# A change to a kernel

A Trainium2 kernel in Tile for eight cores. Each change is traced through the code before it is run; then its result is given, and at the end why.

## The inputs

From the reference program:

~~~python
kernel_name = 'mk_cond_seq_d1_seqx_r4_96e6b1'
~~~

The reference program's inputs, by name, type and shape, before any split over the cores:

~~~text
x: bfloat16 [8, 512, 256]
cond_1024: bfloat16 [8, 256]
L0_cond_Wc: bfloat16 [256, 1536]
L0_cond_bc: bfloat16 [1536]
L0_cond_Wq: bfloat16 [256, 256]
L0_cond_bq: bfloat16 [256]
L0_cond_Wk: bfloat16 [256, 256]
L0_cond_bk: bfloat16 [256]
L0_cond_Wv: bfloat16 [256, 256]
L0_cond_bv: bfloat16 [256]
L0_cond_Wo: bfloat16 [256, 256]
L0_cond_bo: bfloat16 [256]
L0_cond_W1: bfloat16 [256, 1024]
L0_cond_b1: bfloat16 [1024]
L0_cond_W2: bfloat16 [1024, 256]
L0_cond_b2: bfloat16 [256]
~~~

## The kernel

This version passes the check below.

~~~python
import concourse.bass as bass
import concourse.tile as tile
from concourse import mybir
from concourse.libnrt import (
    PhysicalAddress,
    get_dma_mask_from_physical,
    logical_to_physical_core_id,
)
from concourse.masks import make_identity
F32 = mybir.dt.float32
BF16 = mybir.dt.bfloat16
ALU = mybir.AluOpType
ACTF = mybir.ActivationFunctionType
ET = mybir.EngineType
PSUM = bass.MemoryType.PSUM
CORES = ("core_a", "core_b", "hbm")
EPS = 1e-5
def input_shard_spec():
    return {"x": (CORES, None, None), "cond_1024": (CORES, None)}
CHUNKS = ((0, 256), (256, 128), (384, 128))
I32 = mybir.dt.int32
def kernel(tc, ins, outs):
    nc = tc.nc
    out = outs[0]
    x, cond = ins["x"], ins["cond_1024"]
    Wc, bc = ins["L0_cond_Wc"], ins["L0_cond_bc"]
    Wq, bq = ins["L0_cond_Wq"], ins["L0_cond_bq"]
    Wk, bk = ins["L0_cond_Wk"], ins["L0_cond_bk"]
    Wv, bv = ins["L0_cond_Wv"], ins["L0_cond_bv"]
    Wo, bo = ins["L0_cond_Wo"], ins["L0_cond_bo"]
    W1, b1 = ins["L0_cond_W1"], ins["L0_cond_b1"]
    W2, b2 = ins["L0_cond_W2"], ins["L0_cond_b2"]
    with (
        tc.sbuf_pool(name="p", bufs=1) as P,
        tc.sbuf_pool(name="w", bufs=2) as W,
        tc.sbuf_pool(name="wt", bufs=14) as WTP,
        tc.tile_pool(name="ps_s", bufs=3, space=PSUM) as PS,
        tc.tile_pool(name="ps_y", bufs=1, space=PSUM) as PY,
        tc.tile_pool(name="ps_m", bufs=1, space=PSUM) as PM,
    ):
        RC = P.tile([2, 128], BF16, name="RC")
        RB = P.tile([20, 128], BF16, name="RB")
        RQ = P.tile([8, 4, 32], BF16, name="RQ")
        xs = P.tile([128, 4, 256], BF16, name="xs")
        xv = x[0].rearrange("(t p) h -> p t h", p=128)
        wc = P.tile([128, 2, 1536], BF16, name="wc")
        wcv = Wc[:, :].rearrange("(a p) n -> p a n", p=128)
        wq = P.tile([128, 2, 256], BF16, name="wq")
        wk = P.tile([128, 2, 256], BF16, name="wk")
        wv = P.tile([128, 2, 256], BF16, name="wv")
        wo = P.tile([128, 2, 256], BF16, name="wo")
        w1 = P.tile([128, 2, 1024], BF16, name="w1")
        w2 = P.tile([128, 8, 256], BF16, name="w2")
        bvb = P.tile([128, 256], BF16, name="bvb")
        bob = P.tile([128, 256], BF16, name="bob")
        b2b = P.tile([128, 256], BF16, name="b2b")
        bcg = P.tile([128, 2, 256], BF16, name="bcg")
        b1r = P.tile([128, 1024], BF16, name="b1r")
        R1 = P.tile([8, 128], BF16, name="R1")
        def half(w):
            return w[:, :].rearrange("(a p) n -> p a n", p=128)
        nc.gpsimd.memset(RQ[:], 0.0)
        nc.sync.dma_start(out=xs[:, 0:2, :], in_=xv[:, 0:2, :])
        nc.scalar.dma_start(out=RC[:, :], in_=cond[:, :].rearrange("o (r k) -> (o r) k", k=128))
        nc.sync.dma_start(out=xs[:, 2:4, :], in_=xv[:, 2:4, :])
        nc.scalar.dma_start(out=wc[:, :, 0:512], in_=wcv[:, :, 0:512])
        nc.gpsimd.dma_start(out=RB[0:12, :], in_=bc[:].rearrange("(r k) -> r k", k=128))
        nc.gpsimd.dma_start(out=RQ[0:4, :, 0:16], in_=bq[:].rearrange("(g j c) -> g j c", g=4, j=4))
        nc.gpsimd.dma_start(out=RQ[4:8, :, 0:16], in_=bk[:].rearrange("(g j c) -> g j c", g=4, j=4))
        ident = P.tile([128, 128], BF16, name="ident")
        make_identity(nc, ident[:])
        mhalf = P.tile([128, 4], F32, name="mhalf")
        nc.gpsimd.memset(mhalf[:], -0.5)
        nc.sync.dma_start(out=wq[:], in_=half(Wq))
        nc.scalar.dma_start(out=wk[:], in_=half(Wk))
        nc.sync.dma_start(out=wv[:], in_=half(Wv))
        ob = P.tile([128, 4, 256], BF16, name="ob")
        sched = tc.manual_schedule(engines={ET.PE, ET.Activation, ET.DVE})
        sched.__enter__()
        wtile = P.tile([128, 512], BF16, name="wtile")
        nc.vector.memset(wtile[:], 0.0)
        dum = P.tile([128, 1], F32, name="dum")
        nc.vector.memset(dum[:], 0.0)
        nc.scalar.activation(dum[:], dum[:], ACTF.Tanh)
        def warm(n, pool=PM, tag="m"):
            wp = pool.tile([128, 512], F32, name="warm", tag=tag)
            for _ in range(n):
                nc.tensor.matmul(wp[:], lhsT=wtile[:, 0:128], rhs=wtile[:], start=True, stop=True, skip_group_check=True)
        warm(9)
        wqp = P.tile([128, 2, 16, 32], BF16, name="wqp")
        wkp = P.tile([128, 2, 16, 32], BF16, name="wkp")
        nc.vector.memset(wqp[:], 0.0)
        nc.vector.memset(wkp[:], 0.0)
        va = P.tile([128, 4, 16, 17], BF16, name="va")
        nc.vector.memset(va[:, :, :, 16:17], 1.0)
        ones = P.tile([128, 128], BF16, name="ones")
        nc.vector.memset(ones[:], 1.0)
        cols = P.tile([128, 32], F32, name="cols")
        th = P.tile([128, 2], F32, name="th")
        sg = P.tile([128, 2], F32, name="sg")
        sil = P.tile([128, 2], BF16, name="sil")
        modc = P.tile([128, 8], F32, name="modc")
        st = P.tile([128, 4, 6], F32, name="st")
        mv = P.tile([128, 4, 2], F32, name="mv")
        rs = P.tile([128, 4], F32, name="rs")
        ve = P.tile([128, 4], F32, name="ve")
        xn = P.tile([128, 4, 256], BF16, name="xn")
        qT = P.tile([128, 4, 512], BF16, name="qT")
        kT = P.tile([128, 4, 512], BF16, name="kT")
        QB, KB, B1 = 14, 18, 22
        def stats(t):
            nc.vector.bn_stats(st[:, t, :], xs[:, t, :])
            nc.vector.bn_aggr(mv[:, t, :], st[:, t, :])
        def power(t):
            sl = slice(t, t + 2)
            nc.vector.tensor_scalar_add(ve[:, sl], mv[:, sl, 1], EPS)
            nc.gpsimd.tensor_tensor(rs[:, sl], ve[:, sl], mhalf[:, sl], ALU.pow)
        def normalize(t):
            nc.vector.tensor_scalar(
                xn[:, t, :], xs[:, t, :], mv[:, t, 0:1], rs[:, t : t + 1], ALU.subtract, ALU.mult
            )
        def mods(base, j0):
            mp = PM.tile([128, 512], F32, name="mod_ps", tag="m")
            for j in range(4):
                for a in range(2):
                    nc.tensor.matmul(
                        mp[:, j : j + 1],
                        lhsT=wc[:, a, (j0 + j) * 128 : (j0 + j + 1) * 128],
                        rhs=sil[:, a : a + 1],
                        start=(a == 0),
                        stop=(a == 1),
                    )
            nc.vector.tensor_add(modc[:, base : base + 4], mp[:, 0:4], cols[:, 2 + j0 : 6 + j0])
            nc.vector.tensor_scalar_add(modc[:, base + 2 : base + 4], modc[:, base + 2 : base + 4], 1.0)
        ct_ps = PY.tile([128, 512], BF16, name="ct_ps", tag="y")
        nc.tensor.transpose(ct_ps[:, 0:2], RC[:], ident[0:2, 0:2])
        nc.vector.tensor_copy(cols[:, 0:2], ct_ps[:, 0:2])
        nc.scalar.activation(th[:], cols[:, 0:2], ACTF.Tanh, scale=0.5)
        stats(0)
        nc.vector.tensor_scalar(sg[:], th[:], 0.5, 0.5, ALU.mult, ALU.add)
        nc.vector.tensor_mul(sil[:], sg[:], cols[:, 0:2])
        stats(1)
        power(0)
        nc.tensor.transpose(ct_ps[:, 2:14], RB[0:12, :], ident[0:12, 0:12])
        nc.tensor.transpose(ct_ps[:, 14:22], RQ[:].rearrange("g j c -> g (j c)"), ident[0:8, 0:8])
        stats(2)
        stats(3)
        power(2)
        nc.vector.tensor_copy(cols[:, 2:22], ct_ps[:, 2:22])
        mods(0, 0)
        normalize(0)
        normalize(1)
        normalize(2)
        normalize(3)
        for dst, src in ((wqp, wq), (wkp, wk)):
            nc.scalar.copy(dst[:, :, :, 0:16], src[:].rearrange("p a (h c) -> p a h c", c=16))
        xmT = P.tile([128, 2, 512], BF16, name="xmT")
        warm(3)
        tp = PS.tile([128, 2, 2, 512], BF16, name="xt_ps", tag="s")
        for t in range(4):
            for a in range(2):
                nc.tensor.transpose(
                    tp[:, a, 0, t * 128 : (t + 1) * 128], xn[:, t, a * 128 : (a + 1) * 128], ident[:]
                )
        nc.vector.tensor_scalar(xmT[:, 0, :], tp[:, 0, 0, :], modc[:, 2:3], modc[:, 0:1], ALU.mult, ALU.add)
        nc.scalar.activation(xmT[:, 1, :], tp[:, 1, 0, :], ACTF.Identity, scale=modc[:, 3:4], bias=modc[:, 1:2])
        def proj_mm(pp, w, g):
            for a in range(2):
                nc.tensor.matmul(
                    pp,
                    lhsT=w[:, a, 4 * g : 4 * g + 4, :].rearrange("p h c -> p (h c)"),
                    rhs=xmT[:, a, :],
                    start=(a == 0),
                    stop=(a == 1),
                )
        def proj(g, w, dst, cb):
            pp = PM.tile([128, 512], F32, name="qk_ps", tag="m")
            proj_mm(pp[:], w, g)
            nc.vector.tensor_scalar_add(dst[:, g, :], pp[:], cols[:, cb + g : cb + g + 1])
        def projq(g):
            proj(g, wqp, qT, QB)
        def projk(g):
            proj(g, wkp, kT, KB)
        pp = PS.tile([128, 2, 512], F32, name="qk0_ps", tag="s")
        proj_mm(pp[:, 0, :], wqp, 0)
        proj_mm(pp[:, 1, :], wkp, 0)
        nc.vector.tensor_scalar_add(qT[:, 0, :], pp[:, 0, :], cols[:, QB : QB + 1])
        nc.scalar.activation(kT[:, 0, :], pp[:, 1, :], ACTF.Identity, bias=cols[:, KB : KB + 1])
        def vproj(k0):
            vp = PM.tile([128, 2, 256], F32, name="v_ps", tag="m")
            for i in range(2):
                kt = k0 + i
                for a in range(2):
                    nc.tensor.matmul(
                        vp[:, i, :],
                        lhsT=xmT[:, a, kt * 128 : (kt + 1) * 128],
                        rhs=wv[:, a, :],
                        start=(a == 0),
                        stop=(a == 1),
                    )
            for i in range(2):
                nc.vector.tensor_add(
                    va[:, k0 + i, :, 0:16],
                    vp[:, i, :].rearrange("p (h c) -> p h c", c=16),
                    bvb[:].rearrange("p (h c) -> p h c", c=16),
                )
        ys = P.tile([128, 4, 256], BF16, name="ys")
        yT = P.tile([128, 2, 512], BF16, name="yT")
        pairs = [(c, g, kp) for c, (q0, n) in enumerate(CHUNKS) for g in range(4) for kp in range(n // 128)]
        wts = {}
        def scores(p):
            c, g, kp = pairs[p]
            q0, n = CHUNKS[c]
            nk = 512 // n
            sp = [PS.tile([128, 2, nk, n], F32, name="s_ps", tag="s") for _ in range(2)]
            for kk in range(nk):
                kt = kp * nk + kk
                for j in range(4):
                    nc.tensor.matmul(
                        sp[j // 2][:, j % 2, kk, :],
                        lhsT=kT[32 * j : 32 * j + 32, g, kt * 128 : (kt + 1) * 128],
                        rhs=qT[32 * j : 32 * j + 32, g, q0 : q0 + n],
                        start=True,
                        stop=True,
                        skip_group_check=True,
                    )
            for i in range(2):
                wt = WTP.tile([128, 2, nk, n], BF16, name="wt", tag="wt")
                nc.scalar.activation(wt[:], sp[i][:], ACTF.Exp, scale=1.0 / 16.0)
                wts[p, i] = wt
        ycur = {}
        def av(p):
            c, g, kp = pairs[p]
            q0, n = CHUNKS[c]
            nk, nq = 512 // n, n // 128
            last = kp == nq - 1
            if kp == 0:
                ycur[0] = PY.tile([128, 512], F32, name="y_ps", tag="y")
            yp = ycur[0][:, 0 : nq * 68].rearrange("p (t j c) -> p t j c", t=nq, j=4)
            first = kp == 0
            for j in range(4):
                wt = wts[p, j // 2]
                for kk in range(nk):
                    kt = kp * nk + kk
                    for t in range(nq):
                        nc.tensor.matmul(
                            yp[:, t, j, :],
                            lhsT=wt[:, j % 2, kk, t * 128 : (t + 1) * 128],
                            rhs=va[:, kt, 4 * g + j, :],
                            start=first,
                            stop=(last and j == 3 and kk == nk - 1 and t == nq - 1),
                            skip_group_check=True,
                        )
                        first = False
            wts.pop((p, 0))
            wts.pop((p, 1))
            if last:
                t0 = q0 // 128
                rc = W.tile([128, 2, 4], F32, name="rc", tag="rc")
                nc.vector.reciprocal(rc[:, 0:nq, :], yp[:, :, :, 16])
                nc.vector.tensor_tensor(
                    ys[:, t0 : t0 + nq, 64 * g : 64 * g + 64].rearrange("p t (j c) -> p t j c", c=16),
                    yp[:, :, :, 0:16],
                    rc[:, 0:nq, :].unsqueeze(3).to_broadcast([128, nq, 4, 16]),
                    ALU.mult,
                )
        gb = P.tile([128, 2, 256], BF16, name="gb")
        silb = P.tile([128, 2, 128], BF16, name="silb")
        wog = P.tile([128, 2, 256], BF16, name="wog")
        w2g = P.tile([128, 8, 256], BF16, name="w2g")
        gbo = P.tile([128, 256], F32, name="gbo")
        gb2 = P.tile([128, 256], F32, name="gb2")
        xg = P.tile([128, 4, 256], F32, name="xg")
        def gains():
            nc.vector.tensor_copy(silb[:], sil[:].unsqueeze(2).to_broadcast([128, 2, 128]))
            gp = PM.tile([128, 2, 256], F32, name="g_ps", tag="m")
            for i, c0 in enumerate((512, 1280)):
                for a in range(2):
                    nc.tensor.matmul(
                        gp[:, i, :], lhsT=silb[:, a, :], rhs=wc[:, a, c0 : c0 + 256], start=(a == 0), stop=(a == 1)
                    )
            nc.vector.tensor_add(gb[:], gp[:], bcg[:])
            for a in range(2):
                nc.gpsimd.tensor_mul(wog[:, a, :], wo[:, a, :], gb[:, 0, :])
            nc.gpsimd.tensor_mul(gbo[:], gb[:, 0, :], bob[:])
            for t in range(4):
                nc.gpsimd.tensor_add(xg[:, t, :], xs[:, t, :], gbo[:])
            nc.gpsimd.tensor_mul(gb2[:], gb[:, 1, :], b2b[:])
            for m in range(8):
                nc.gpsimd.tensor_mul(w2g[:, m, :], w2[:, m, :], gb[:, 1, :])
        def mods2():
            mods(4, 6)
            b1_ps = PM.tile([128, 8], BF16, name="b1_ps", tag="m")
            nc.tensor.transpose(b1_ps[:], R1[:], ident[0:8, 0:8])
            nc.vector.tensor_copy(cols[:, B1 : B1 + 8], b1_ps[:])
        x1 = P.tile([128, 4, 256], F32, name="x1")
        x1b = P.tile([128, 4, 256], F32, name="x1b")
        x2n = P.tile([128, 4, 256], BF16, name="x2n")
        st2 = P.tile([128, 4, 6], F32, name="st2")
        mv2 = P.tile([128, 4, 2], F32, name="mv2")
        nv = P.tile([128, 4], F32, name="nv")
        nh = P.tile([128, 4], F32, name="nh")
        ni = P.tile([128, 4], I32, name="ni")
        ny = P.tile([128, 4], F32, name="ny")
        na = P.tile([128, 4], F32, name="na")
        xm2 = P.tile([128, 2, 512], BF16, name="xm2")
        hs = P.tile([128, 8, 384], F32, name="hs")
        hT = P.tile([128, 8, 512], BF16, name="hT")
        def tiles(c):
            q0, n = CHUNKS[c]
            return range(q0 // 128, (q0 + n) // 128)
        def ytrans(c):
            q0, n = CHUNKS[c]
            tp = PM.tile([128, 2, n], BF16, name="yt_ps", tag="m")
            for a in range(2):
                for i, t in enumerate(tiles(c)):
                    nc.tensor.transpose(
                        tp[:, a, i * 128 : (i + 1) * 128], ys[:, t, a * 128 : (a + 1) * 128], ident[:]
                    )
            nc.vector.tensor_copy(yT[:, :, q0 : q0 + n], tp[:])
        def wo_mm(c):
            q0, n = CHUNKS[c]
            nq = n // 128
            op = PM.tile([128, nq, 256], F32, name="o_ps", tag="m")
            for i, t in enumerate(tiles(c)):
                for a in range(2):
                    nc.tensor.matmul(
                        op[:, i, :],
                        lhsT=yT[:, a, t * 128 : (t + 1) * 128],
                        rhs=wog[:, a, :],
                        start=(a == 0),
                        stop=(a == 1),
                    )
            t0 = q0 // 128
            nc.vector.tensor_add(x1[:, t0 : t0 + nq, :], op[:], xg[:, t0 : t0 + nq, :])
            for t in tiles(c):
                nc.vector.bn_stats(st2[:, t, :], x1[:, t, :])
                nc.vector.bn_aggr(mv2[:, t, :], st2[:, t, :])
        def rsqrt2(c):
            q0, n = CHUNKS[c]
            sl = slice(q0 // 128, (q0 + n) // 128)
            v = nc.vector
            v.tensor_scalar_add(nv[:, sl], mv2[:, sl, 1], EPS)
            v.tensor_scalar(ni[:, sl], nv[:, sl].bitcast(I32), 1, None, ALU.arith_shift_right)
            v.tensor_scalar(ny[:, sl].bitcast(I32), ni[:, sl], -1.0, float(0x5F3759DF), ALU.mult, ALU.add)
            v.tensor_scalar_mul(nh[:, sl], nv[:, sl], -0.5)
            for _ in range(3):
                v.tensor_mul(na[:, sl], ny[:, sl], ny[:, sl])
                v.tensor_mul(na[:, sl], na[:, sl], nh[:, sl])
                v.scalar_tensor_tensor(ny[:, sl], na[:, sl], 1.5, ny[:, sl], ALU.add, ALU.mult)
            for t in tiles(c):
                v.tensor_scalar(
                    x2n[:, t, :], x1[:, t, :], mv2[:, t, 0:1], ny[:, t : t + 1], ALU.subtract, ALU.mult
                )
        def x2trans(c):
            q0, n = CHUNKS[c]
            tp = PM.tile([128, 2, n], BF16, name="x2t_ps", tag="m")
            for a in range(2):
                for i, t in enumerate(tiles(c)):
                    nc.tensor.transpose(
                        tp[:, a, i * 128 : (i + 1) * 128], x2n[:, t, a * 128 : (a + 1) * 128], ident[:]
                    )
            for a in range(2):
                nc.vector.tensor_scalar(
                    xm2[:, a, q0 : q0 + n], tp[:, a, :], modc[:, 6 + a : 7 + a], modc[:, 4 + a : 5 + a], ALU.mult, ALU.add
                )
        def skip2(c):
            for t in tiles(c):
                nc.vector.tensor_add(x1b[:, t, :], x1[:, t, :], gb2[:])
        def w1_mm(dst, c, m, start):
            q0, n = CHUNKS[c]
            for a in range(2):
                nc.tensor.matmul(
                    dst,
                    lhsT=w1[:, a, m * 128 : (m + 1) * 128],
                    rhs=xm2[:, a, q0 : q0 + n],
                    start=(start and a == 0),
                    stop=(a == 1),
                    skip_group_check=True,
                )
        def w1_part(c, m0):
            q0, n = CHUNKS[c]
            nm = 512 // n
            hp = PM.tile([128, nm, n], F32, name="h_ps", tag="m")
            for i in range(nm):
                w1_mm(hp[:, i, :], c, m0 + i, True)
            nc.vector.tensor_tensor(
                hs[:, m0 : m0 + nm, q0 : q0 + n],
                hp[:],
                cols[:, B1 + m0 : B1 + m0 + nm].unsqueeze(2).to_broadcast([128, nm, n]),
                ALU.add,
            )
        def gelu(c, m0, m1):
            q0, n = CHUNKS[c]
            nc.scalar.activation(hT[:, m0:m1, q0 : q0 + n], hs[:, m0:m1, q0 : q0 + n], ACTF.Gelu)
        def w2_mm(c):
            q0, n = CHUNKS[c]
            nq = n // 128
            fp = PS.tile([128, nq, 256], F32, name="f_ps", tag="s")
            for i, t in enumerate(tiles(c)):
                for m in range(8):
                    nc.tensor.matmul(
                        fp[:, i, :],
                        lhsT=hT[:, m, t * 128 : (t + 1) * 128],
                        rhs=w2g[:, m, :],
                        start=(m == 0),
                        stop=(m == 7),
                    )
            t0 = q0 // 128
            nc.vector.tensor_add(ob[:, t0 : t0 + nq, :], fp[:], x1b[:, t0 : t0 + nq, :])
        f = {
            0: [lambda: projq(1), lambda: projk(1)],
            1: [lambda: projq(2), lambda: projk(2)],
            2: [lambda: projq(3), lambda: projk(3)],
            3: [lambda: vproj(0), lambda: vproj(2)],
            4: ["av0", "av1", gains],
            5: ["av2", "av3", mods2, lambda: warm(1)],
            6: ["av4", "av5", lambda: warm(2)],
            7: ["av6", lambda: warm(3)],
            8: ["av7", lambda: warm(3)],
            9: ["av8", lambda: ytrans(0), lambda: warm(2)],
            10: ["av9", lambda: wo_mm(0), lambda: rsqrt2(0)],
            11: ["av10", lambda: warm(1), lambda: x2trans(0), lambda: skip2(0)],
            12: ["av11", lambda: w1_part(0, 0), lambda: w1_part(0, 2)],
            13: ["av12", lambda: ytrans(1), lambda: w1_part(0, 4), lambda: wo_mm(1), lambda: rsqrt2(1)],
            14: ["av13", lambda: w1_part(0, 6), lambda: x2trans(1), lambda: skip2(1)],
            15: ["av14", lambda: w1_part(1, 0), lambda: w1_part(1, 4)],
        }
        for p in range(len(pairs)):
            scores(p)
            if p == 0:
                nc.sync.dma_start(out=wc[:, :, 512:1536], in_=wcv[:, :, 512:1536])
                nc.sync.dma_start(out=wo[:], in_=half(Wo))
                nc.gpsimd.dma_start(out=bvb[:], in_=bv[:].partition_broadcast(128))
                nc.gpsimd.dma_start(out=bcg[:, 0, :], in_=bc[512:768].partition_broadcast(128))
                nc.gpsimd.dma_start(out=bcg[:, 1, :], in_=bc[1280:1536].partition_broadcast(128))
                nc.gpsimd.dma_start(out=bob[:], in_=bo[:].partition_broadcast(128))
                nc.gpsimd.dma_start(out=b2b[:], in_=b2[:].partition_broadcast(128))
                nc.gpsimd.dma_start(out=R1[:], in_=b1[:].rearrange("(r k) -> r k", k=128))
                nc.gpsimd.memset(b1r[:], 0.0)
                nc.gpsimd.dma_start(out=b1r[0:1, :], in_=b1[:].rearrange("(o k) -> o k", o=1))
                nc.sync.dma_start(out=w1[:], in_=half(W1))
                nc.sync.dma_start(out=w2[:], in_=W2[:, :].rearrange("(m p) n -> p m n", p=128))
            for e in f.get(p, []):
                if isinstance(e, str):
                    av(int(e[2:]))
                else:
                    e()
        av(15)
        gelu(0, 0, 4)
        gelu(0, 4, 8)
        gelu(1, 0, 8)
        ytrans(2)
        h2 = PS.tile([128, 8, 128], F32, name="h2_ps", tag="s")
        for m in range(8):
            nc.tensor.matmul(
                h2[:, m, :],
                lhsT=b1r[:, m * 128 : (m + 1) * 128],
                rhs=ones[:],
                start=(m % 4 == 0),
                stop=False,
                skip_group_check=True,
            )
        wo_mm(2)
        rsqrt2(2)
        warm(2)
        x2trans(2)
        skip2(2)
        w2_mm(0)
        for m in range(8):
            w1_mm(h2[:, m, :], 2, m, False)
        nc.scalar.activation(hT[:, :, 384:512], h2[:], ACTF.Gelu)
        w2_mm(1)
        w2_mm(2)
        sched.__exit__(None, None, None)
        gath = [P.tile([128, 8, n // 128, 256], BF16, name=f"gath{c}") for c, (q0, n) in enumerate(CHUNKS)]
        outv = out[:, :, :].rearrange("b (t p) h -> p b t h", p=128)
        with tc.collective(replica_groups=[list(range(8))], shared_outs=[g[:] for g in gath], sems=len(CHUNKS)) as cc:
            for arm in tc.SwitchCoreId([ET.Pool, ET.SP], n=128):
                me = arm.logical
                r, base = me % 8, me - me % 8
                dst = logical_to_physical_core_id(base, arm.node_id_4, trn_type="TRN2")
                total = 0
                for rr in range(1, 8):
                    ph = logical_to_physical_core_id(base + rr, arm.node_id_4, trn_type="TRN2")
                    total += bin(get_dma_mask_from_physical(ph, dst)).count("1")
                pa = PhysicalAddress.from_phys(dst, node_id=arm.node_id_4)
                if r == 0:
                    cc.wait_entry_barrier(synchronizes=[g[:] for g in gath])
                for c, (q0, n) in enumerate(CHUNKS):
                    ts = slice(q0 // 128, (q0 + n) // 128)
                    if r == 0:
                        nc.sync.dma_start(out=outv[:, 0, ts], in_=ob[:, ts])
                        cc.wait_inc(cc.sems[c], total, acquire=[gath[c][:]])
                        for rr in range(1, 8):
                            nc.sync.dma_start(out=outv[:, rr, ts], in_=gath[c][:, rr])
                    else:
                        cc.remote_dma(
                            gath[c][:, r].rearrange("p t h -> p (t h)"),
                            ob[:, ts].rearrange("p t h -> p (t h)"),
                            remote_sem=cc.sems[c],
                            pid=pa.pnc,
                            routing_id=pa.rid,
                            dma_engine_mask=get_dma_mask_from_physical(arm.pa.phys, dst),
                        )
~~~

## The check

Each version is built for the chip and then run in the instruction-level simulator with its race detector on. The run must end, and the outputs must be finite and agree with the reference within bounds. A version can fail by a data race, a semaphore race, a deadlock, NaN or inf, wrong values, a read of memory that it has not written, or a refusal by the build. The simulator fills memory that was never written with NaN and refuses most reads of bytes that still belong to an earlier tile. Tile gives a tile its slot at its first write; tiles of one tag take their slots in the order in which the code first writes them, while other ready work may be reordered; a deadlock over slots is found when the kernel is built. The race detector takes semaphore waits and drains, with what follows from them, as order. Queue order serves between TensorE's matmuls and transposes, except in the row-tile case below; on another engine it does not order a compute instruction's write after an earlier compute instruction's read, whatever the distance. It also counts as data races, when nothing orders them, two engines on one PSUM bank and 32-partition quadrant, reads included; two matmuls from different row tiles of one tiling mode into one bank and quadrant; and two Pool instructions in which different Q7 cores both read or both write the same 16 partitions, the cores being counted from each operand's start partition. A wait on an engine's compute instruction covers its earlier compute instructions. Most reads of SBUF or PSUM bytes last written under another tensor's name are refused, padding included.

## Change 1, to the kernel above

~~~diff
--- before.py
+++ after.py
@@ -59,24 +59,22 @@
         R1 = P.tile([8, 128], BF16, name="R1")
         def half(w):
             return w[:, :].rearrange("(a p) n -> p a n", p=128)
-        nc.gpsimd.memset(RQ[:], 0.0)
         nc.sync.dma_start(out=xs[:, 0:2, :], in_=xv[:, 0:2, :])
         nc.scalar.dma_start(out=RC[:, :], in_=cond[:, :].rearrange("o (r k) -> (o r) k", k=128))
         nc.sync.dma_start(out=xs[:, 2:4, :], in_=xv[:, 2:4, :])
         nc.scalar.dma_start(out=wc[:, :, 0:512], in_=wcv[:, :, 0:512])
-        nc.gpsimd.dma_start(out=RB[0:12, :], in_=bc[:].rearrange("(r k) -> r k", k=128))
-        nc.gpsimd.dma_start(out=RQ[0:4, :, 0:16], in_=bq[:].rearrange("(g j c) -> g j c", g=4, j=4))
-        nc.gpsimd.dma_start(out=RQ[4:8, :, 0:16], in_=bk[:].rearrange("(g j c) -> g j c", g=4, j=4))
-        ident = P.tile([128, 128], BF16, name="ident")
-        make_identity(nc, ident[:])
-        mhalf = P.tile([128, 4], F32, name="mhalf")
-        nc.gpsimd.memset(mhalf[:], -0.5)
         nc.sync.dma_start(out=wq[:], in_=half(Wq))
         nc.scalar.dma_start(out=wk[:], in_=half(Wk))
         nc.sync.dma_start(out=wv[:], in_=half(Wv))
         ob = P.tile([128, 4, 256], BF16, name="ob")
-        sched = tc.manual_schedule(engines={ET.PE, ET.Activation, ET.DVE})
+        sched = tc.manual_schedule(engines={ET.PE, ET.Activation, ET.DVE, ET.Pool, ET.SP})
         sched.__enter__()
+        ident = P.tile([128, 128], BF16, name="ident")
+        make_identity(nc, ident[:])
+        nc.gpsimd.dma_start(out=RB[0:12, :], in_=bc[:].rearrange("(r k) -> r k", k=128))
+        nc.gpsimd.memset(RQ[:], 0.0)
+        nc.gpsimd.dma_start(out=RQ[0:4, :, 0:16], in_=bq[:].rearrange("(g j c) -> g j c", g=4, j=4))
+        nc.gpsimd.dma_start(out=RQ[4:8, :, 0:16], in_=bk[:].rearrange("(g j c) -> g j c", g=4, j=4))
         wtile = P.tile([128, 512], BF16, name="wtile")
         nc.vector.memset(wtile[:], 0.0)
         dum = P.tile([128, 1], F32, name="dum")
@@ -86,7 +84,7 @@
             wp = pool.tile([128, 512], F32, name="warm", tag=tag)
             for _ in range(n):
                 nc.tensor.matmul(wp[:], lhsT=wtile[:, 0:128], rhs=wtile[:], start=True, stop=True, skip_group_check=True)
-        warm(9)
+        warm(14, PS, "s")
         wqp = P.tile([128, 2, 16, 32], BF16, name="wqp")
         wkp = P.tile([128, 2, 16, 32], BF16, name="wkp")
         nc.vector.memset(wqp[:], 0.0)
@@ -103,18 +101,17 @@
         st = P.tile([128, 4, 6], F32, name="st")
         mv = P.tile([128, 4, 2], F32, name="mv")
         rs = P.tile([128, 4], F32, name="rs")
-        ve = P.tile([128, 4], F32, name="ve")
         xn = P.tile([128, 4, 256], BF16, name="xn")
         qT = P.tile([128, 4, 512], BF16, name="qT")
         kT = P.tile([128, 4, 512], BF16, name="kT")
         QB, KB, B1 = 14, 18, 22
         def stats(t):
-            nc.vector.bn_stats(st[:, t, :], xs[:, t, :])
-            nc.vector.bn_aggr(mv[:, t, :], st[:, t, :])
-        def power(t):
+            for i in (t, t + 1):
+                nc.vector.bn_stats(st[:, i, :], xs[:, i, :])
+            for i in (t, t + 1):
+                nc.vector.bn_aggr(mv[:, i, :], st[:, i, :])
             sl = slice(t, t + 2)
-            nc.vector.tensor_scalar_add(ve[:, sl], mv[:, sl, 1], EPS)
-            nc.gpsimd.tensor_tensor(rs[:, sl], ve[:, sl], mhalf[:, sl], ALU.pow)
+            nc.gpsimd.tensor_scalar(rs[:, sl], mv[:, sl, 1], EPS, -0.5, ALU.add, ALU.pow)
         def normalize(t):
             nc.vector.tensor_scalar(
                 xn[:, t, :], xs[:, t, :], mv[:, t, 0:1], rs[:, t : t + 1], ALU.subtract, ALU.mult
@@ -134,34 +131,31 @@
             nc.vector.tensor_scalar_add(modc[:, base + 2 : base + 4], modc[:, base + 2 : base + 4], 1.0)
         ct_ps = PY.tile([128, 512], BF16, name="ct_ps", tag="y")
         nc.tensor.transpose(ct_ps[:, 0:2], RC[:], ident[0:2, 0:2])
-        nc.vector.tensor_copy(cols[:, 0:2], ct_ps[:, 0:2])
-        nc.scalar.activation(th[:], cols[:, 0:2], ACTF.Tanh, scale=0.5)
-        stats(0)
-        nc.vector.tensor_scalar(sg[:], th[:], 0.5, 0.5, ALU.mult, ALU.add)
-        nc.vector.tensor_mul(sil[:], sg[:], cols[:, 0:2])
-        stats(1)
-        power(0)
+        warm(4, PS, "s")
         nc.tensor.transpose(ct_ps[:, 2:14], RB[0:12, :], ident[0:12, 0:12])
         nc.tensor.transpose(ct_ps[:, 14:22], RQ[:].rearrange("g j c -> g (j c)"), ident[0:8, 0:8])
+        stats(0)
+        nc.scalar.copy(cols[:, 0:2], ct_ps[:, 0:2])
+        nc.scalar.activation(th[:], cols[:, 0:2], ACTF.Tanh, scale=0.5)
+        nc.scalar.copy(cols[:, 2:22], ct_ps[:, 2:22])
         stats(2)
-        stats(3)
-        power(2)
-        nc.vector.tensor_copy(cols[:, 2:22], ct_ps[:, 2:22])
+        nc.vector.tensor_scalar(sg[:], th[:], 0.5, 0.5, ALU.mult, ALU.add)
+        normalize(0)
+        nc.vector.tensor_mul(sil[:], sg[:], cols[:, 0:2])
+        normalize(1)
         mods(0, 0)
-        normalize(0)
-        normalize(1)
         normalize(2)
         normalize(3)
         for dst, src in ((wqp, wq), (wkp, wk)):
             nc.scalar.copy(dst[:, :, :, 0:16], src[:].rearrange("p a (h c) -> p a h c", c=16))
         xmT = P.tile([128, 2, 512], BF16, name="xmT")
-        warm(3)
         tp = PS.tile([128, 2, 2, 512], BF16, name="xt_ps", tag="s")
         for t in range(4):
             for a in range(2):
                 nc.tensor.transpose(
                     tp[:, a, 0, t * 128 : (t + 1) * 128], xn[:, t, a * 128 : (a + 1) * 128], ident[:]
                 )
+        warm(2, PS, "s")
         nc.vector.tensor_scalar(xmT[:, 0, :], tp[:, 0, 0, :], modc[:, 2:3], modc[:, 0:1], ALU.mult, ALU.add)
         nc.scalar.activation(xmT[:, 1, :], tp[:, 1, 0, :], ACTF.Identity, scale=modc[:, 3:4], bias=modc[:, 1:2])
         def proj_mm(pp, w, g):
@@ -173,21 +167,22 @@
                     start=(a == 0),
                     stop=(a == 1),
                 )
-        def proj(g, w, dst, cb):
-            pp = PM.tile([128, 512], F32, name="qk_ps", tag="m")
+        def proj(g, w, dst, cb, pool, tag):
+            pp = pool.tile([128, 512], F32, name="qk_ps", tag=tag)
             proj_mm(pp[:], w, g)
             nc.vector.tensor_scalar_add(dst[:, g, :], pp[:], cols[:, cb + g : cb + g + 1])
         def projq(g):
-            proj(g, wqp, qT, QB)
+            proj(g, wqp, qT, QB, PM, "m")
         def projk(g):
-            proj(g, wkp, kT, KB)
+            proj(g, wkp, kT, KB, PY, "y")
         pp = PS.tile([128, 2, 512], F32, name="qk0_ps", tag="s")
         proj_mm(pp[:, 0, :], wqp, 0)
         proj_mm(pp[:, 1, :], wkp, 0)
         nc.vector.tensor_scalar_add(qT[:, 0, :], pp[:, 0, :], cols[:, QB : QB + 1])
         nc.scalar.activation(kT[:, 0, :], pp[:, 1, :], ACTF.Identity, bias=cols[:, KB : KB + 1])
         def vproj(k0):
-            vp = PM.tile([128, 2, 256], F32, name="v_ps", tag="m")
+            pool, tag = ((PM, "m"), (PY, "y"))[k0 // 2]
+            vp = pool.tile([128, 2, 256], F32, name="v_ps", tag=tag)
             for i in range(2):
                 kt = k0 + i
                 for a in range(2):
@@ -229,32 +224,31 @@
                 nc.scalar.activation(wt[:], sp[i][:], ACTF.Exp, scale=1.0 / 16.0)
                 wts[p, i] = wt
         ycur = {}
-        def av(p):
+        def av(p, halves=(0, 1)):
             c, g, kp = pairs[p]
             q0, n = CHUNKS[c]
             nk, nq = 512 // n, n // 128
             last = kp == nq - 1
-            if kp == 0:
+            if kp == 0 and 0 in halves:
                 ycur[0] = PY.tile([128, 512], F32, name="y_ps", tag="y")
             yp = ycur[0][:, 0 : nq * 68].rearrange("p (t j c) -> p t j c", t=nq, j=4)
-            first = kp == 0
-            for j in range(4):
-                wt = wts[p, j // 2]
-                for kk in range(nk):
-                    kt = kp * nk + kk
-                    for t in range(nq):
-                        nc.tensor.matmul(
-                            yp[:, t, j, :],
-                            lhsT=wt[:, j % 2, kk, t * 128 : (t + 1) * 128],
-                            rhs=va[:, kt, 4 * g + j, :],
-                            start=first,
-                            stop=(last and j == 3 and kk == nk - 1 and t == nq - 1),
-                            skip_group_check=True,
-                        )
-                        first = False
-            wts.pop((p, 0))
-            wts.pop((p, 1))
-            if last:
+            first = kp == 0 and 0 in halves
+            for i in halves:
+                wt = wts.pop((p, i))
+                for j in (2 * i, 2 * i + 1):
+                    for kk in range(nk):
+                        kt = kp * nk + kk
+                        for t in range(nq):
+                            nc.tensor.matmul(
+                                yp[:, t, j, :],
+                                lhsT=wt[:, j % 2, kk, t * 128 : (t + 1) * 128],
+                                rhs=va[:, kt, 4 * g + j, :],
+                                start=first,
+                                stop=(last and j == 3 and kk == nk - 1 and t == nq - 1),
+                                skip_group_check=True,
+                            )
+                            first = False
+            if last and 1 in halves:
                 t0 = q0 // 128
                 rc = W.tile([128, 2, 4], F32, name="rc", tag="rc")
                 nc.vector.reciprocal(rc[:, 0:nq, :], yp[:, :, :, 16])
@@ -342,12 +336,15 @@
             v = nc.vector
             v.tensor_scalar_add(nv[:, sl], mv2[:, sl, 1], EPS)
             v.tensor_scalar(ni[:, sl], nv[:, sl].bitcast(I32), 1, None, ALU.arith_shift_right)
+            v.tensor_scalar_mul(nh[:, sl], nv[:, sl], -0.5)
             v.tensor_scalar(ny[:, sl].bitcast(I32), ni[:, sl], -1.0, float(0x5F3759DF), ALU.mult, ALU.add)
-            v.tensor_scalar_mul(nh[:, sl], nv[:, sl], -0.5)
             for _ in range(3):
-                v.tensor_mul(na[:, sl], ny[:, sl], ny[:, sl])
-                v.tensor_mul(na[:, sl], na[:, sl], nh[:, sl])
-                v.scalar_tensor_tensor(ny[:, sl], na[:, sl], 1.5, ny[:, sl], ALU.add, ALU.mult)
+                for t in tiles(c):
+                    s = slice(t, t + 1)
+                    v.scalar_tensor_tensor(na[:, s], ny[:, s], nh[:, s], ny[:, s], ALU.mult, ALU.mult)
+                for t in tiles(c):
+                    s = slice(t, t + 1)
+                    v.scalar_tensor_tensor(ny[:, s], na[:, s], 1.5, ny[:, s], ALU.add, ALU.mult)
             for t in tiles(c):
                 v.tensor_scalar(
                     x2n[:, t, :], x1[:, t, :], mv2[:, t, 0:1], ny[:, t : t + 1], ALU.subtract, ALU.mult
@@ -408,70 +405,81 @@
                     )
             t0 = q0 // 128
             nc.vector.tensor_add(ob[:, t0 : t0 + nq, :], fp[:], x1b[:, t0 : t0 + nq, :])
+        def later_loads():
+            nc.sync.dma_start(out=wc[:, :, 512:1536], in_=wcv[:, :, 512:1536])
+            nc.sync.dma_start(out=wo[:], in_=half(Wo))
+            nc.gpsimd.dma_start(out=bvb[:], in_=bv[:].partition_broadcast(128))
+            nc.gpsimd.dma_start(out=bcg[:, 0, :], in_=bc[512:768].partition_broadcast(128))
+            nc.gpsimd.dma_start(out=bcg[:, 1, :], in_=bc[1280:1536].partition_broadcast(128))
+            nc.gpsimd.dma_start(out=bob[:], in_=bo[:].partition_broadcast(128))
+            nc.gpsimd.dma_start(out=b2b[:], in_=b2[:].partition_broadcast(128))
+            nc.gpsimd.dma_start(out=R1[:], in_=b1[:].rearrange("(r k) -> r k", k=128))
+            nc.gpsimd.memset(b1r[:], 0.0)
+            nc.gpsimd.dma_start(out=b1r[0:1, :], in_=b1[:].rearrange("(o k) -> o k", o=1))
+            nc.sync.dma_start(out=w1[:], in_=half(W1))
+            nc.sync.dma_start(out=w2[:], in_=W2[:, :].rearrange("(m p) n -> p m n", p=128))
+        h2 = {}
+        def bias2():
+            h2[0] = PS.tile([128, 8, 128], F32, name="h2_ps", tag="s")
+            for m in range(8):
+                nc.tensor.matmul(
+                    h2[0][:, m, :],
+                    lhsT=b1r[:, m * 128 : (m + 1) * 128],
+                    rhs=ones[:],
+                    start=(m % 4 == 0),
+                    stop=False,
+                    skip_group_check=True,
+                )
+        def w1_last():
+            for m in range(8):
+                w1_mm(h2[0][:, m, :], 2, m, False)
+            nc.scalar.activation(hT[:, :, 384:512], h2[0][:], ACTF.Gelu)
+        L = lambda fn, *a: (fn, a)
         f = {
-            0: [lambda: projq(1), lambda: projk(1)],
-            1: [lambda: projq(2), lambda: projk(2)],
-            2: [lambda: projq(3), lambda: projk(3)],
-            3: [lambda: vproj(0), lambda: vproj(2)],
-            4: ["av0", "av1", gains],
-            5: ["av2", "av3", mods2, lambda: warm(1)],
-            6: ["av4", "av5", lambda: warm(2)],
-            7: ["av6", lambda: warm(3)],
-            8: ["av7", lambda: warm(3)],
-            9: ["av8", lambda: ytrans(0), lambda: warm(2)],
-            10: ["av9", lambda: wo_mm(0), lambda: rsqrt2(0)],
-            11: ["av10", lambda: warm(1), lambda: x2trans(0), lambda: skip2(0)],
-            12: ["av11", lambda: w1_part(0, 0), lambda: w1_part(0, 2)],
-            13: ["av12", lambda: ytrans(1), lambda: w1_part(0, 4), lambda: wo_mm(1), lambda: rsqrt2(1)],
-            14: ["av13", lambda: w1_part(0, 6), lambda: x2trans(1), lambda: skip2(1)],
-            15: ["av14", lambda: w1_part(1, 0), lambda: w1_part(1, 4)],
+            0: [L(later_loads), L(projq, 1), L(projk, 1), L(projq, 2)],
+            1: [L(projk, 2), L(projq, 3), L(projk, 3)],
+            2: [L(vproj, 0), L(vproj, 2), L(warm, 2)],
+            3: [L(av, 0), L(gains), L(av, 1)],
+            4: [L(av, 2), L(mods2), L(warm, 2)],
+            5: [L(av, 3), L(warm, 3)],
+            6: [L(av, 4), L(warm, 3)],
+            7: [L(av, 5), L(warm, 3)],
+            8: [L(av, 6), L(warm, 3)],
+            9: [L(av, 7), L(warm, 3)],
+            10: [L(av, 8), L(ytrans, 0), L(warm, 2)],
+            11: [L(wo_mm, 0), L(rsqrt2, 0), L(av, 9), L(warm, 2)],
+            12: [L(av, 10), L(x2trans, 0), L(skip2, 0), L(warm, 2)],
+            13: [L(w1_part, 0, 0), L(av, 11), L(w1_part, 0, 2)],
+            14: [L(ytrans, 1), L(av, 12), L(w1_part, 0, 4)],
+            15: [L(wo_mm, 1), L(rsqrt2, 1), L(av, 13), L(w1_part, 0, 6)],
+            16: [
+                L(av, 14),
+                L(x2trans, 1),
+                L(skip2, 1),
+                L(av, 15, (0,)),
+                L(w1_part, 1, 0),
+                L(av, 15, (1,)),
+                L(gelu, 0, 0, 4),
+                L(gelu, 0, 4, 8),
+                L(w1_part, 1, 4),
+                L(gelu, 1, 0, 8),
+                L(ytrans, 2),
+                L(bias2),
+                L(wo_mm, 2),
+                L(rsqrt2, 2),
+                L(w2_mm, 0),
+                L(x2trans, 2),
+                L(w1_last),
+                L(skip2, 2),
+                L(w2_mm, 1),
+                L(w2_mm, 2),
+            ],
         }
-        for p in range(len(pairs)):
-            scores(p)
-            if p == 0:
-                nc.sync.dma_start(out=wc[:, :, 512:1536], in_=wcv[:, :, 512:1536])
-                nc.sync.dma_start(out=wo[:], in_=half(Wo))
-                nc.gpsimd.dma_start(out=bvb[:], in_=bv[:].partition_broadcast(128))
-                nc.gpsimd.dma_start(out=bcg[:, 0, :], in_=bc[512:768].partition_broadcast(128))
-                nc.gpsimd.dma_start(out=bcg[:, 1, :], in_=bc[1280:1536].partition_broadcast(128))
-                nc.gpsimd.dma_start(out=bob[:], in_=bo[:].partition_broadcast(128))
-                nc.gpsimd.dma_start(out=b2b[:], in_=b2[:].partition_broadcast(128))
-                nc.gpsimd.dma_start(out=R1[:], in_=b1[:].rearrange("(r k) -> r k", k=128))
-                nc.gpsimd.memset(b1r[:], 0.0)
-                nc.gpsimd.dma_start(out=b1r[0:1, :], in_=b1[:].rearrange("(o k) -> o k", o=1))
-                nc.sync.dma_start(out=w1[:], in_=half(W1))
-                nc.sync.dma_start(out=w2[:], in_=W2[:, :].rearrange("(m p) n -> p m n", p=128))
-            for e in f.get(p, []):
-                if isinstance(e, str):
-                    av(int(e[2:]))
-                else:
-                    e()
-        av(15)
-        gelu(0, 0, 4)
-        gelu(0, 4, 8)
-        gelu(1, 0, 8)
-        ytrans(2)
-        h2 = PS.tile([128, 8, 128], F32, name="h2_ps", tag="s")
-        for m in range(8):
-            nc.tensor.matmul(
-                h2[:, m, :],
-                lhsT=b1r[:, m * 128 : (m + 1) * 128],
-                rhs=ones[:],
-                start=(m % 4 == 0),
-                stop=False,
-                skip_group_check=True,
-            )
-        wo_mm(2)
-        rsqrt2(2)
-        warm(2)
-        x2trans(2)
-        skip2(2)
-        w2_mm(0)
-        for m in range(8):
-            w1_mm(h2[:, m, :], 2, m, False)
-        nc.scalar.activation(hT[:, :, 384:512], h2[:], ACTF.Gelu)
-        w2_mm(1)
-        w2_mm(2)
+        for p in range(len(pairs) + 1):
+            if p < len(pairs):
+                scores(p)
+            for fn, a in f[p]:
+                fn(*a)
         sched.__exit__(None, None, None)
         gath = [P.tile([128, 8, n // 128, 256], BF16, name=f"gath{c}") for c, (q0, n) in enumerate(CHUNKS)]
         outv = out[:, :, :].rearrange("b (t p) h -> p b t h", p=128)
@@ -492,8 +500,8 @@
                     if r == 0:
                         nc.sync.dma_start(out=outv[:, 0, ts], in_=ob[:, ts])
                         cc.wait_inc(cc.sems[c], total, acquire=[gath[c][:]])
-                        for rr in range(1, 8):
-                            nc.sync.dma_start(out=outv[:, rr, ts], in_=gath[c][:, rr])
+                        for t in range(q0 // 128, (q0 + n) // 128):
+                            nc.sync.dma_start(out=outv[:, 1:8, t], in_=gath[c][:, 1:8, t - q0 // 128])
                     else:
                         cc.remote_dma(
                             gath[c][:, r].rearrange("p t h -> p (t h)"),
~~~

### Trace

1. The diff in order.
   - Input section: `RQ` memset, the `RB`/`RQ` loads and `make_identity` move inside the schedule; `mhalf` goes; `ET.Pool` and `ET.SP` join `manual_schedule`.
   - `warm(9)` on "m" becomes `warm(14, PS, "s")`; later `warm(4, PS, "s")` and `warm(2, PS, "s")` replace `warm(3)`.
   - `ve` and `power` go; `stats(t)` handles two tiles and ends in `nc.gpsimd.tensor_scalar(rs...)`.
   - The `ct_ps` copies move from DVE to ACT; normalizes are reordered.
   - `projk` and `vproj(2)` take PY "y".
   - `av` gains `halves`.
   - `rsqrt2` works per column with fused ops.
   - The late loads, `h2` and tail become functions in table `f`, keys 0 to 16.
   - The gathered output is stored per `t` over ranks 1:8.

2. Input section. Does `RQ` get its zeros before its loads? `nc.gpsimd.memset(RQ[:], 0.0)` precedes both `nc.gpsimd.dma_start(out=RQ[...])`; they share the tile, so Tile records a write-after-write and the DMA waits. The memset covers 8 partitions from start 0, hence one Q7 core. `RB[0:12]` is fully loaded, and only those rows are read. `ident` is written before the first transpose in program order. The body of `make_identity` is not printed. No use of `mhalf`, `ve` or `power` survives: the new `stats` uses immediates.

3. Could adding Pool and SP to the fixed order deadlock? Pool's order is identity, RB load, RQ memset and loads, `rs` for 0:2, `rs` for 2:4, `later_loads`, then `gains`. Each waits only on things written earlier in the program, among them DVE `bn_aggr` for `rs`, and `gb`, `wo`, `w2`, `bob`, `b2b` and `xs` for `gains`. DVE waits on `rs` in `normalize(0)`, which follows. SP has only the loads `wc`, `wo`, `w1`, `w2`, which read no tile. No wait points forward.

4. The new Pool operand: `nc.gpsimd.tensor_scalar(rs[:, sl], mv[:, sl, 1], EPS, -0.5, ALU.add, ALU.pow)`. Input and output are SBUF, fp32, start partition 0, two columns each; the input steps two elements. GpSimd is barred from PSUM, and none is touched. Value: (var + eps)^-0.5, as before. `stats(0)` fills `mv` columns 0 and 1 before it, `stats(2)` columns 2 and 3. The pow operation was already used on this engine in tensor-tensor form; the Trainium skill does not say whether the scalar form takes it as second operation. A small risk remains there.

5. PSUM space: "s" tiles reach 4 KiB, two banks, times 3 is six; PY one, PM one; eight. Unchanged.

6. The `ct_ps` reads. PE writes columns 0:2, 2:14, 14:22, then ACT runs `scalar.copy(cols[:, 0:2]...)`, the tanh, and `scalar.copy(cols[:, 2:22]...)`. All three transposes are earlier in program order, and the bank tracker orders ACT after PE. Counts 2, 12 and 8 are even and begin on 4-byte boundaries, so the pairwise write of 2-byte transposes described on the PSUM page of the Trainium skill lands in place. DVE now reads `cols` from SBUF. `sg`, then `sil`, precede `mods(0, 0)`, whose addition reads `cols[:, 2:6]` already written. PE waits for `sil`; DVE produces it ahead of the mods addition. No cycle.

7. Slots of "s": the first writes are warm14, warm4, `xt_ps`, warm2, `qk0_ps`, then scores(0). A warm tile has no reader. Could scores, whose `lhsT=kT[32 * j : 32 * j + 32, ...]` uses row tiles 0, 32, 64, 96, enter a warm slot with only queue order behind it? With three slots warm2 takes a warm slot, `qk0_ps` the other, and a scores(0) tile may take warm2's. Scores reads `kT[:, 0, :]`, written by ACT after `proj_mm(pp[:, 1, :], wkp, 0)` completes on PE, and that matmul follows warm2. A wait on it covers earlier PE instructions, so the chain PE to ACT to PE orders warm2 before scores. Within one scores call each `j` owns a bank (`sp[j // 2][:, j % 2]`, 512 fp32). Closed.

8. Tag "y", one slot: `ct_ps`, `projk(1)`, `projk(2)`, `projk(3)`, `vproj(2)`, then `y_ps`. `vproj` with k0 = 0 picks index 0 (PM), with 2 index 1 (PY). Every earlier tile's last read is before the next first write. `av(0)` and `av(1)` share one `y_ps`; `gains` between them uses "m". Likewise av2/av3 and av4/av5: only "m" warms lie between. Pairs 0 to 7 have two `kp`; pairs 8 to 15 have one.

9. Split `av(15)`: half 0 allocates `ycur[0]` and starts with `first=True`; half 1 has `first = kp == 0 and 0 in halves` = False. The initial start cleared the bank's bits, so columns of j = 2 overwrite at kk = 0 and accumulate afterwards. `w1_part(1, 0)` between them writes "m". The reciprocal runs only with half 1. Normal calls produce the old sequence. The `pop((p, i))` is once per half.

10. WTP, 14 slots, two tiles per pair. Tile 15 is (7,0); `av(0)` ran at p = 3. Later lag is at most three pairs, about 8 tiles live. No forward wait.

11. Producers against consumers in `f`. Scores(2) needs group 1: `projq(1)`, `projk(1)` at p = 0. Scores(4) and (6) need groups 2 and 3, done by p = 1. `vproj` at 2 precedes `av(0)` at 3. `ytrans(0)` at 10 follows av7 at 9; `ytrans(1)` at 14 follows av11 at 13; `ytrans(2)` follows both av15 halves. `x2trans(0)` at 12 follows `rsqrt2(0)` at 11. `w1_part(0, 0/2/4/6)` at 13, 13, 14, 15 precede both chunk-0 gelus at 16; `gelu(1, 0, 8)` follows (1,0) and (1,4). `mods2` at 4 supplies B1 columns and `modc[4:8]`. `skip2` precedes each `w2_mm`. Keys 0 to 16 exist, and the loop runs 17 trips.

12. The tail on "s": `h2` takes two banks in `bias2`, with starts at m = 0 and 4 only. `w2_mm(0)` holds another slot, so `w1_last` accumulates onto intact bits. f1 and f2 can use freed slots: f0's reader and the `h2` gelu are earlier than f2. `b1r` is zeroed and row 0 loaded at p = 0, before its read.

13. `rsqrt2`: `na = (ny * nh) * ny`, then `ny = (na + 1.5) * ny`, with nh = -0.5 v: the same Newton step. `nh[:, s]` is [128,1] fp32; every input starts at partition 0. Each column's read-after-write and in-place `ny` write are Tile dependencies. The `nh` move is harmless.

14. Output: `outv[:, 1:8, t]` and `gath[c][:, 1:8, t - q0 // 128]` are both [128, 7, 256]. Trips: c = 0 gives t = 0, 1; c = 1 gives 2; c = 2 gives 3. Rank 0 is stored from `ob`; ranks 1:8 are covered by `acquire=[gath[c][:]]`. The semaphore totals are untouched, and no destination element repeats.

15. Weighing. No race, slot cycle, unwritten read or wrong value follows from the printed lines. The riskiest new access is the scores write into a slot last used by an unread warm tile; `nc.scalar.activation(kT[:, 0, :], pp[:, 1, :], ...)` supplies its ordering. The residue is the unprinted `make_identity` under the fixed order and the Pool add-then-pow form. The forecast is a pass.

Verdict before the run: it passes the check (chance of passing: 88 in 100).

### Result

The version was refused by the build.

~~~text
AssertionError: tensor_scalar on nc.gpsimd: op0=add and op1=pow must each be one of bypass, add, subtract, mult, max, min, is_equal, is_gt, is_ge, is_le, is_lt, the Pool engine's TENSOR_SCALAR op set (neuron-cc: NCC_IXCG966 "Instruction engine check failed (Pool)"; a bit-vector op pair is a Vector-engine-only form there, NCC_IBIR766). not_equal and the bit-vector ops run on nc.vector.tensor_scalar; divide, pow, mod and abs_max on neither engine's tensor_scalar
~~~

## Trying a fix

Step 4 already found this fault. The message names `op0=add and op1=pow`; `nc.gpsimd.tensor_scalar(rs[:, sl], ...)` is the only such call, and `pow` is its refused half. A repair needs `pow` in the tensor-tensor form, so `ve` and `mhalf` must return.

~~~diff
--- before.py
+++ after.py
@@ -102,4 +102,7 @@
         mv = P.tile([128, 4, 2], F32, name="mv")
         rs = P.tile([128, 4], F32, name="rs")
+        ve = P.tile([128, 4], F32, name="ve")
+        mhalf = P.tile([128, 4], F32, name="mhalf")
+        nc.gpsimd.memset(mhalf[:], -0.5)
         xn = P.tile([128, 4, 256], BF16, name="xn")
         qT = P.tile([128, 4, 512], BF16, name="qT")
@@ -112,5 +115,6 @@
                 nc.vector.bn_aggr(mv[:, i, :], st[:, i, :])
             sl = slice(t, t + 2)
-            nc.gpsimd.tensor_scalar(rs[:, sl], mv[:, sl, 1], EPS, -0.5, ALU.add, ALU.pow)
+            nc.vector.tensor_scalar_add(ve[:, sl], mv[:, sl, 1], EPS)
+            nc.gpsimd.tensor_tensor(rs[:, sl], ve[:, sl], mhalf[:, sl], ALU.pow)
         def normalize(t):
             nc.vector.tensor_scalar(
~~~

Both calls are those of the passing kernel, so the build should accept them. `mhalf` is set on Pool before either `rs`, and DVE writes `ve` before Pool reads it; no wait points forward. The two small tiles add 32 bytes of data per partition and no PSUM. All operands start at partition 0. The build stopped early, so a later fault in the new order, the tail or the gathered stores could still show; none is visible. Chance of passing: 85 in 100.

The patched version passed the check.

The pass confirms that the build takes this form and that the rest of change 1 holds in the simulator; it was not run on a chip. The patch cures the fault. "Step 4 already found this fault" says too much: step 4 named the doubt, left it open and did not predict a refusal. "A repair needs `pow` in the tensor-tensor form" is too strong, since `rsqrt2` in this kernel takes the same inverse square root on DVE without `pow`. "so `ve` and `mhalf` must return" is too strong as well: `pow` in the tensor-tensor form needs its exponent tensor, but the sum could go into `rs` itself, or be made on Pool, whose set has add. DVE takes the addition back, so change 1's removal of it is given up.

## Why change 1 failed

The rule comes from the message: a Pool `tensor_scalar` may combine only operations of a fixed set, and both of its operations are tested while the kernel is built, so this version stops at the call in `stats(0)`, the first to reach it. `pow` is accepted by neither engine's `tensor_scalar`. Before the change these lines were protected because the addition and the power were separate instructions, with the exponent held in a tensor.

On a chip. The build refuses this version, so no program exists and nothing reaches a chip.

The trace in hindsight. Step 4 reached the deciding line and carried the legality of `pow` in one instruction towards another: "The pow operation was already used on this engine in tensor-tensor form". It left "A small risk remains there", and step 15 forecast a pass with that question still open. The printed warning was the shape of the earlier code: it spent a constant tile, a memset, a spare `ve` tile and a DVE instruction on what one scalar instruction with two immediates would have done. That suggests, without proving, that the scalar form was unavailable; the exact operation set stands only in the message. Step 2's remark that no use of `mhalf`, `ve` or `power` survives is true, but it treated their removal as tidying, not as the loss of the permitted form.

Step 8 also misstates a detail: "only "m" warms lie between" is false of av2/av3, since `L(mods2)` and `scores(5)` lie between them too, and of av4/av5, since `scores(7)` does. None of these uses tag "y", so its conclusion stands. The build of change 1 stopped at the assertion, so it tested nothing that the other steps conclude; the patched version keeps the rest of change 1, and its pass bears on those conclusions together.

To carry over. When a change writes a `tensor_scalar` on Pool, by fusing two instructions or otherwise, check each of its operations against that instruction's own set on that engine: `pow` is accepted in Pool's `tensor_tensor`, but in the `tensor_scalar` of neither Pool nor DVE.
